# A change to a kernel

A Trainium2 kernel in raw Bass. Each change is traced through the code before it is run; then its result is given, and at the end why.

## The inputs

The reference program's inputs, by name, type and shape:

~~~text
x: float32 [4, 48, 256, 256]
L0_conv_w_hidden: float32 [288, 48, 1, 1]
L0_conv_b_hidden: float32 [288]
L0_conv_w_dw: float32 [288, 1, 3, 3]
L0_conv_b_dw: float32 [288]
L0_conv_gamma: float32 [96]
L0_conv_beta: float32 [96]
L0_conv_w_out: float32 [48, 96, 1, 1]
L0_conv_b_out: float32 [48]
L1_conv_w_in: float32 [288, 48]
L1_conv_w_dw: float32 [288, 1, 3, 3]
L1_conv_fft_mask: float32 [288, 1, 1, 8, 5]
L1_conv_w_out: float32 [48, 144]
L2_conv_w1_off: float32 [48, 48, 3, 3]
L2_conv_b1_off: float32 [48]
L2_conv_w2_off: float32 [4, 48, 1, 1]
L2_conv_b2_off: float32 [4]
L2_conv_w1_mod: float32 [48, 48, 3, 3]
L2_conv_b1_mod: float32 [48]
L2_conv_w2_mod: float32 [48, 48, 1, 1]
L2_conv_b2_mod: float32 [48]
L3_conv_w_in: float32 [192, 48]
L3_conv_w_dw: float32 [192, 1, 3, 3]
L3_conv_fft_w: float32 [48, 1, 1, 8, 5]
L3_conv_w_out: float32 [48, 96]
~~~

## The kernel

This version passes the check below. Parts that the changes do not touch are left out, as marked.

~~~python
import concourse.bass as bass
from concourse import mybir
from contextlib import ExitStack
import numpy as np
F32 = mybir.dt.float32
F32R = mybir.dt.float32r
I32 = mybir.dt.int32
ALU = mybir.AluOpType
ACT = mybir.ActivationFunctionType
AX = mybir.AxisListType
ds = bass.ds
C = 48
CP = C + 1
W = 256
WP = W + 2
GROUPS = 16
PATCH = 8
SROWS = 8
QROWS = 2
QPX = QROWS * W
NQ = SROWS // QROWS
NT = SROWS * W // 128
# ... lines 23 to 29 left out
    rows = [(c, 1, None) for c in range(CP)] + [(c, 0, None) for c in range(CP)]
# ... lines 31 to 43 left out
    for p, (c, _, _) in enumerate(stack_planes()):
# ... lines 45 to 48 left out
    rows = np.array([dy for _, dy, _ in stack_planes()])
# ... lines 50 to 105 left out
    at, where = 0, {}
# ... lines 107 to 116 left out
def allocators(nc, ctx, tag):
    def sb(name, shape, dt=F32):
        return ctx.enter_context(nc.sbuf_tensor(f"{tag}_{name}", shape, dt))
    def pb(name, shape=(128, 512)):
        return ctx.enter_context(nc.psum_tensor(f"{tag}_{name}", list(shape), F32))
    return sb, pb
def semaphores(env, tag, names):
    keys = [("all" if n == "turn" else tag, n) for n in names]
    for k in keys:
        if k not in env.sems:
            env.sems[k] = env.ctx.enter_context(env.nc.semaphore("_".join(k)))
    return [env.sems[k] for k in keys]
def planes(t, b, c0, cn, row, rows, col=0, cols=WP):
    return t[ds(b, 1), c0:c0 + cn, ds(row, rows), col:col + cols].rearrange("a c y x -> (a c) y x")
def shifted(t, b, c0, cn, row, dx):
    flat = t[ds(b, 1), c0:c0 + cn, :, :].rearrange("a c y x -> (a c) (y x)")
    return flat[:, ds(row * WP + dx, SROWS * WP)].rearrange("p (y x) -> p y x", x=WP)
def load_stack(eng, src, b, y, stack, rest, sem):
    for dx in range(3):
        for c, n in ((0, 16), (16, REST - 16)):
            eng.dma_start(rest[dx * REST + c:dx * REST + c + n, :, :], shifted(src, b, LOWC + c, n, y + 2, dx)).then_inc(sem, 16)
    for at, dy in ((0, 1), (CP, 0)):
# ... lines 139 to 147 left out
    for dx in range(3):
        for lo, hi, dy in ((0, CP, 1), (CP, 2 * CP, 0), (2 * CP, 128, 2)):
# ... lines 150 to 152 left out
    nc, B = env.nc, len(images)
# ... lines 154 to 157 left out
    env.fold_calls, env.fold_images = calls + 1, done + B
    with ExitStack() as ctx:
        sb, pb = allocators(nc, ctx, f"f{tag}{b0}")
# ... lines 161 to 205 left out
def credit(eng, *sems, n=1):
    for s in sems:
        eng.sem_inc(s, n * CREDIT)
def conv_pass(pe, out, ws, wr, xs, xr, q, lo, hi):
    r0 = QROWS * q
    for dx in range(3):
# ... lines 212 to 214 left out
        mm = pe.matmul(out, wr[i][0:NREST, lo:hi], xr[j][0:NREST, r0:r0 + QROWS, 0:W], start=False, stop=(i, j) == HALVES[-1])
    return mm
HALVES = ((0, 0), (0, 1), (1, 0))
# ... lines 218 to 223 left out
    for dx in range(3):
# ... lines 225 to 227 left out
    nc, S = env.nc, env.S
    with ExitStack() as ctx:
        sb, pb = allocators(nc, ctx, "st")
# ... lines 231 to 250 left out
def layer0(env, src, dst, p, b, boxes=None):
    nc, B, S = env.nc, env.B, env.S
    U = S // 2
    C2, C6 = 2 * C, 6 * C
    with ExitStack() as ctx:
        sb, pb = allocators(nc, ctx, f"a{b}")
# ... lines 257 to 277 left out
        p_f = [pb("p_f0"), pb("p_f1")]
        p_o, p_c, p_v, p_y = pb("p_o"), pb("p_c"), pb("p_v"), pb("p_y")
        (weights_loaded, fold_ready, folded, w_ready, loaded0, loaded1,
# ... lines 281 to 283 left out
         upper_done, lower_done) = semaphores(env, "a", [
# ... lines 285 to 287 left out
             "t1_ready", "t2_ready", "v_ready", "t3_ready", "y_ready", "res_ready", "stats_done",
             "turn", "cleared", "x_loaded0", "x_loaded1", "stored0", "stored1", "upper_done", "lower_done"])
# ... lines 290 to 295 stand in the diff
            for k in range(8):
                step(0, k, n0 + k, True, k >= 1, k >= 2, k >= 3)
# ... lines 298 to 307 left out
        with nc.Block() as block:
# ... lines 309 to 361 left out
            def _(pe):
# ... lines 363 to 367 left out
                def begin(n0):
                    pe.wait_ge(res_ready, n0)
                    pe.wait_ge(fold_ready, (b + 1) * 2)
                    pe.matmul(p_v[:, 0:C6], fold[:, 0:128], wh[:], start=True, stop=True).then_inc(folded, 1)
                    pe.matmul(p_y[0:NREST, 0:C6], fold[:, 128:NSTK], wh[:], start=True, stop=True).then_inc(folded, 1)
                    pe.wait_ge(w_ready, (b + 1) * 9)
                def conv_qk(k, n, half):
# ... lines 375 to 381 left out
                    for t in range(2):
                        dst_ = bank[:, t * 2 * C2:(t + 1) * 2 * C2]
                        for dx in range(3):
# ... lines 385 to 392 stand in the diff
                            pe.wait_ge(prod_ready, 2 * n - 1)
                        for i in range(2):
                            m = pe.matmul(banks[i][0:NPROD, 0:4 * C2], env.c("products")[64 * h:64 * h + 64, :],
                                          qk[k % 2][64 * h:64 * h + 64, :, i * C2:(i + 1) * C2], start=True, stop=True)
                        m.then_inc(f_ready, 1)
                def step(u, k, n, front, back, back2, back3):
# ... lines 399 to 421 left out
                    if back:
# ... lines 423 to 429 left out
                        conv_pass(pe, p_v[0:C2, :], ws, we, xs[(k - 1) % 2], xe[(k - 1) % 2], 0, 0, C2).then_inc(v_ready, 1)
                        pe.wait_ge(sq_ready, n)
                        pe.wait_ge(res_ready, n - 1)
                        for t in range(4):
# ... lines 434 to 440 stand in the diff
                            m = pe.matmul(p_o[0:C2, 128 * t:128 * t + 128], rs[:, t:t + 1].broadcast_to([128, C2]), env.c("ident"), start=True, stop=True)
# ... lines 442 to 444 left out
            def _(act):
# ... lines 446 to 451 stand in the diff
                        act.wait_ge(qk_ready, 2 * n + half + 1)
                        act.wait_ge(f_ready, 2 * (n - 1))
                        act.activation(qk[k % 2][:, 2 * half:2 * half + 2, :].rearrange("p t c -> p (t c)"),
                                       p_qk[half][:, 0:4 * C2], ACT.Copy).then_inc(qk_copied, 1)
# ... lines 456 to 467 left out
                    if back:
# ... lines 469 to 473 left out
                        act.activation(sd[:], p_y[:, 0:4], ACT.Sqrt, bias=env.eps[:, 0:1]).then_inc(sd_ready, 1)
                    if front:
                        for h in range(2):
                            act.wait_ge(f_ready, 2 * n + h + 1)
# ... lines 478 to 483 stand in the diff
                        act.activation(rb[:], p_o[0:C2, :], ACT.Copy).then_inc(rb_ready, 1)
# ... lines 485 to 489 left out
            def _(dve):
# ... lines 491 to 514 left out
                def step(u, k, n, front, back, back2, back3):
                    if back2:
# ... lines 517 to 522 left out
                        dve.scalar_tensor_tensor(out=rows, in0=p_y[0:CP, :].rearrange("p (y x) -> p y x", x=W), scalar=bo[:, 0:1],
                                                 in1=rows, op0=ALU.add, op1=ALU.add).then_inc(res_ready, 1)
                        dve.wait_ge(res_ready, n - 1)
                        q = n - n_first - 2
# ... lines 527 to 532 stand in the diff
                        dve.reciprocal(rs[:], sd[:]).then_inc(rs_ready, 1)
                    if front:
                        for h in range(2):
                            bank = p_f[1] if h == 0 else p_qk[1]
# ... lines 537 to 548 left out
                    if front:
                        dve.wait_ge(upper_done, 2 * n + 2)
                        dve.wait_ge(v_ready, n - 1)
# ... lines 552 to 569 stand in the diff
        x, xr, out = sb("x", [CP, SROWS, WP]), sb("xr", [CP, SROWS, WP]), sb("out", [CP, SROWS, WP])
        win, w = sb("win", [CP, NC]), sb("w", [CP, NC])
        fold = sb("fold", [CP, 128])
        dwc = sb("dwc", [112, 3, 9])
        diag = sb("diag", [112, sum(PE_TAPS), 112])
        mask40, mask = sb("mask40", [40, NC]), sb("mask", [128, NC])
        wo1, wo2 = sb("wo1", [96, CP]), sb("wo2", [112, CP])
# ... lines 577 to 587 stand in the diff
        (weights_loaded, zeroed, diag_ready, mask_mm, mask_ready, fold_ready, folded, w_ready,
         x_loaded, xt_ready, xr_loaded, in_ready, in_copied, f_ready, masked, inv_ready, z_ready, z_copied,
         zrow_ready, conv_ready, chain, acc_ready, gelu_ready, mul_ready, y_ready, res_ready,
         stats_done, out_free, stored, cleared, turn) = semaphores(env, "b", [
             "weights_loaded", "zeroed", "diag_ready", "mask_mm", "mask_ready", "fold_ready", "folded",
# ... lines 593 to 609 stand in the diff
                for t, v in ((win[:], p["win"]), (mask40[:], p["mask"]), (wo1[:], p["wo"][0:96, :]), (wo2[HI, :], p["wo"][96:144, :])):
                    sp.dma_start(t, v).then_inc(weights_loaded, 16)
                for g in range(3):
# ... lines 613 to 623 stand in the diff
                start(pool, out_free, 1)
                with pool.Fori(0, S1) as s:
                    pool.wait_ge(res_ready, (b * S1 + s + 2) * NQ)
# ... lines 627 to 632 left out
                    pool.sem_inc(out_free, 1)
                pool.dma_start(dst[b, :, 0, :], src[b, :, 0, :]).then_inc(cleared, 16)
                pool.dma_start(dst[b, :, H + 1:H + 9, :], src[b, :, H + 1:H + 9, :]).then_inc(cleared, 16)
# ... lines 636 to 669 stand in the diff
                            pe.wait_ge(in_copied, n * NT + t)
                            pe.matmul(p_in[:, 0:NC], xt[:, t, :], w[:], start=True, stop=True).then_inc(in_ready, 1)
# ... lines 672 to 675 left out
                        if front and 2 <= t < NT + 2:
                            k = t - 2
                            pe.wait_ge(masked, n * NT + k + 1)
                            if k % 4 == 0:
                                pe.wait_ge(z_copied, n * 12 + 3 * (k // 4))
                            for g in range(3):
# ... lines 682 to 739 stand in the diff
                                          ALU.mult).then_inc(diag_ready, 1)
                dve.wait_ge(mask_mm, b + 1)
# ... lines 742 to 801 stand in the diff
    R2 = 2 * C
    with ExitStack() as ctx:
        sb, pb = allocators(nc, ctx, f"i{b}")
# ... lines 805 to 808 left out
        acc = [sb(f"acc{i}", [128, 2, SROWS + 1, R2]) for i in range(2)]
# ... lines 810 to 817 left out
        CHAIN = 2 * (SROWS - 2)
# ... lines 819 to 821 left out
        def pipeline(eng, begin, step):
            n0, l0 = b * S + 2, b * (S // 2)
            begin(n0, l0 + 1)
            step(n0, 0, l0 + 1, True, True)
            with eng.Fori(0, S // 2 - 1) as u:
                step(n0 + u * 2 + 1, 1, l0 + u + 1, False, True)
                step(n0 + u * 2 + 2, 0, l0 + u + 2, False, True)
            step(n0 + S - 1, 1, l0 + S // 2, False, False)
# ... lines 830 to 862 left out
                def begin(n0, load):
                    pe.wait_ge(fold_ready, (b + 1) * 2)
                    pe.matmul(p_n[:, 0:CP], fold[:], env.c("ident")[0:CP, 0:CP], start=True, stop=True).then_inc(turned, 1)
                    pe.wait_ge(norm_ready, b + 1)
                    tokens(n0, 0, load)
# ... lines 868 to 894 left out
                def step(n, par, load, first, more):
                    if more:
                        halves(n + 1, 1 - par)
# ... lines 898 to 909 left out
                def begin(n0, load):
                    dve.wait_ge(p_ready, n0 * 4)
                    make_fold(dve, env, "c", b, fold[:], 128, fold_ready, b * 2)
                    dve.wait_ge(turned, b + 1)
                    dve.tensor_copy(norm[:], p_n[0:CP, 0:CP]).then_inc(norm_ready, 1)
                    halves(n0, 0)
# ... lines 916 to 941 left out
class Spill:
    def __init__(self, env):
        U = env.S // 2
        self.idx = env.nc.dram_tensor("spill_idx", [env.B, U, 128, 2 * NT * 4], I32, kind="Internal").ap()
        self.wt = env.nc.dram_tensor("spill_wt", [env.B, U, 128, 2 * NT * 16], F32, kind="Internal").ap()
        self.rec = env.nc.dram_tensor("spill_rec", [env.B, U, 128, 2 * NT * C], F32, kind="Internal").ap()
def layer2_front(env, src, p, spill, b):
    nc, S, H = env.nc, env.S, env.H
    U = S // 2
    TRAIN, MINP = 128.0, 2.0
    NS = 4 + C
    HT = NT // 2
    N2 = 2 * NT
    with ExitStack() as ctx:
        sb, pb = allocators(nc, ctx, f"c{b}")
# ... lines 957 to 969 left out
        pos, base = sb("pos", [128, N2, 2, 2]), sb("base", [128, N2, 2, 2])
# ... lines 971 to 973 left out
        at = sb("at", [128, N2, 2, 2])
        idxf = sb("idxf", [128, N2, 2, 2])
        idx = [sb(f"idx{i}", [128, N2 * 4], I32) for i in range(2)]
        wt = [sb(f"wt{i}", [128, N2, 4, 2, 2]) for i in range(2)]
# ... lines 978 to 988 left out
        def pipeline(eng, begin, step):
            n0, l0 = b * S + 2, b * U
            begin(n0)
            step(0, n0, 0, l0 + 1, True)
            step(0, n0 + 1, 1, l0 + 1, False)
            with eng.Fori(1, U) as u:
                step(u, n0 + u * 2, 0, l0 + u + 1, False)
                step(u, n0 + u * 2 + 1, 1, l0 + u + 1, False)
# ... lines 997 to 1035 left out
                def begin(n0):
                    pe.wait_ge(fold_ready, (b + 1) * 8)
                    for dx in range(3):
                        for k, dy in enumerate((1, 0, 2)):
                            mm = pe.matmul(p_g[0][:, 96 * dx:96 * dx + 96], folds[:, k, :], w1[:, 3 * dy + dx, :], start=(k == 0), stop=(k == 2))
                    mm.then_inc(folded, 1)
                    for dx in range(3):
                        mm = pe.matmul(p_g[1][0:NREST, 0:96], foldr[:, dx, :], w1[:, 6 + dx, :], start=(dx == 0), stop=(dx == 2))
                    mm.then_inc(folded, 1)
                    pe.wait_ge(w_ready, (b + 1) * 2)
# ... lines 1046 to 1053 left out
                def step(u, n, par, load, first):
                    pe.wait_ge(loaded[par], load * STACK_LOAD)
                    for q in range(NQ):
                        pe.wait_ge(gelu_ready, n * NQ + q - 1)
                        conv_full(pe, p_g[q % 2][0:96, :], wst, wrs, stack[par], rest[par], q, 0, 96).then_inc(conv_ready, 1)
                        if q:
                            second(n, par, q - 1)
                        elif not first:
                            second(n - 1, 1 - par, NQ - 1)
# ... lines 1063 to 1067 left out
                def step(u, n, par, load, first):
                    for q in range(NQ):
                        act.wait_ge(conv_ready, n * NQ + q + 1)
                        act.wait_ge(second_done, n * NQ + q - 1)
                        act.activation(act1[q % 2][:], p_g[q % 2][0:96, :], ACT.Gelu).then_inc(gelu_ready, 1)
# ... lines 1073 to 1081 left out
                def begin(n0):
                    make_fold(dve, env, "c", b, fold[:], NSTK, fold_ready, b * 8)
                    dve.wait_ge(fold_ready, b * 8 + 2)
                    for k in range(3):
                        dve.tensor_tensor(folds[:, k, :], fold[:, 0:128], env.c("block")[:, 128 * k:128 * k + 128], ALU.mult).then_inc(fold_ready, 1)
                        dve.tensor_tensor(foldr[:, k, :], fold[:, 128:NSTK], env.c("rblock")[:, NREST * k:NREST * k + NREST], ALU.mult).then_inc(fold_ready, 1)
                    dve.wait_ge(folded, 2 * (b + 1))
                    dve.tensor_copy(wst[:].rearrange("p d o -> p (d o)"), p_g[0][:, 0:288]).then_inc(w_ready, 1)
                    dve.tensor_copy(wrs[:], p_g[1][0:NREST, 0:96]).then_inc(w_ready, 1)
# ... lines 1091 to 1137 left out
                def take(n, par):
                    for h in range(2):
                        dve.wait_ge(second_done, n * NQ + 2 * h + 2)
                        at_ = NT * par + HT * h
                        dve.tensor_tensor(sub[:, at_:at_ + HT, :], p_s[par][h][:, 0:HT * NS].rearrange("p (t c) -> p t c", c=NS),
                                          b2[:].unsqueeze(1).broadcast_to([128, HT, NS]), ALU.add).then_inc(s_copied, 1)
# ... lines 1144 to 1156 left out
class Boxes:
    NB = 4
    def __init__(self, env, ctx, src, dst, table, spill, b):
        self.env, self.src, self.dst, self.spill, self.b = env, src, dst, spill, b
        self.flat = table.rearrange("x y c -> (x y c)").rearrange("(n o) -> n o", o=1)
        sb, _ = allocators(env.nc, ctx, f"e{b}")
# ... lines 1163 to 1165 left out
        self.wt = [sb(f"wt{i}", [128, NT * 16]) for i in range(2)]
        self.rec = [sb(f"rec{i}", [128, NT, C]) for i in range(2)]
        self.out = [sb(f"out{i}", [CP, SROWS, WP]) for i in range(2)]
# ... lines 1169 to 1177 stand in the diff
        self.n0 = b * (4 * env.S) + CREDIT
        self.U = env.S // 2
# ... lines 1180 to 1212 left out
    def gather(self, pool, lo, hi):
        with pool.Fori(lo // 2, hi // 2) as v:
            for i in range(2):
                pool.wait_ge(self.idx_loaded[i], (self.b * (self.U // 2) + v + 1) * 16)
                for k in range(8):
# ... lines 1218 to 1220 left out
                    for t in range(4):
                        for j in range(4):
                            at = (k * 4 + t) * 4 + j
                            pool.indirect_dma_start(out=self.got[k % 4][:, t, j * REC:(j + 1) * REC], out_offset=None, in_=self.flat,
                                                    in_offset=bass.IndirectOffsetOnAxis(ap=self.idx[i][:, at:at + 1], axis=0)
                                                    ).then_inc(self.gathered[k % 4][t // 2], 16)
# ... lines 1227 to 1255 stand in the diff
    def turn(self, pe, n, k, bank):
        pe.wait_ge(self.v_ready, n + 1)
        for t in range(4):
            mm = pe.matmul(bank[0:CP, 128 * t:128 * t + 128], self.val[k % 2][:, t, :], self.env.c("ident"), start=True, stop=True)
# ... lines 1260 to 1267 left out
        rows = self.out[i][:, QROWS * q:QROWS * (q + 1), 1:1 + W]
# ... lines 1269 to 1271 left out
def layer3(env, src, dst, p, b, boxes=None, half=0):
    nc, S = env.nc, env.S
    U = S // 2
    HID = 96
    NO = 2 * HID
    SLOTS = 8
    HT = NT // 2
    with ExitStack() as ctx:
        sb, pb = allocators(nc, ctx, f"d{b}")
# ... lines 1281 to 1292 left out
        g1 = [sb(f"g1{i}", [HID, QPX]) for i in range(2)]
# ... lines 1294 to 1307 left out
        loaded, x_loaded, stored = [loaded0, loaded1], [x_loaded0, x_loaded1], [stored0, stored1]
        first = b * S + 2
# ... lines 1310 to 1312 left out
        def pipeline(eng, begin, step):
            begin(first)
            for r in range(4):
                step(0, r, first + r, True, r > 0, True)
            if S > 8:
                with eng.Fori(1, S // 4 - 1) as v:
                    for r in range(4):
                        step(v, r, first + v * 4 + r, True, True, True)
            for r in range(4):
                step(S // 4 - 1, r, first + S - 4 + r, True, True, r < 3)
            step(S // 4, 0, first + S, False, True, False)
        def unit(v, r, j):
            return boxes.n0 + half * (4 * U) + v * 8 + (2 * r + j), 2 * r + j, v + half * (U // 2)
        with nc.Block() as block:
# ... lines 1327 to 1379 left out
                def begin(n0):
                    pe.wait_ge(fold_ready, (b + 1) * 2)
                    pe.matmul(p_1[0][:, 0:NO], fold[:, 0:128], win[:], start=True, stop=True).then_inc(folded, 1)
                    pe.matmul(p_2[0][0:NREST, 0:NO], fold[:, 128:NSTK], win[:], start=True, stop=True).then_inc(folded, 1)
                    pe.wait_ge(w_ready, (b + 1) * 8)
# ... lines 1385 to 1432 left out
                def begin(n0):
                    act.wait_ge(loaded0, (b * U + 1) * STACK_LOAD)
                    take_upper(0, n0 * NQ, 0)
# ... lines 1436 to 1456 left out
            def _(dve):
# ... lines 1458 to 1486 left out
                def step(v, r, n, front, back, more):
# ... lines 1488 to 1494 left out
                    def residual(h, j):
# ... lines 1496 to 1499 left out
                        rows = out[1 - k][:, :, c0:c0 + 64].rearrange("p y (t x) -> p t y x", x=16)
                        dve.tensor_tensor(rows, p_c[j][0:CP, :].rearrange("p (t y x) -> p t y x", y=SROWS, x=16), rows, ALU.add).then_inc(res_ready, 1)
                    for i in range(SLOTS):
                        if boxes and back and i == 0:
                            for j in range(2):
                                at, place, pair = unit(v, (r - 1) % 4, j)
# ... lines 1506 to 1512 stand in the diff
                            if i >= 4:
# ... lines 1514 to 1529 left out
def build(nc, where, xp, cst, out, **w):
    B, H = xp.shape[0], xp.shape[2] - 10
    env = Env()
    env.nc, env.B, env.S, env.H = nc, B, H // SROWS, H
    with ExitStack() as ctx:
        env.ctx = ctx
        const = ctx.enter_context(nc.sbuf_tensor("const", [128, cst.shape[1]], F32))
        env.sems, env.fold_calls, env.fold_images = {}, 0, 0
        env.box_stats = (env.S + 1) * SROWS
        env.stats = ctx.enter_context(nc.sbuf_tensor("stats", [CP, env.box_stats + env.S * NQ, 6], F32))
        env.norm = {t: [ctx.enter_context(nc.sbuf_tensor(f"{n}_{t}", [CP, B], F32)) for n in ("r", "nmr")] for t in "abcd"}
        env.eps = ctx.enter_context(nc.sbuf_tensor("eps", [128, 1], F32))
# ... lines 1542 to 1544 left out
        env.c = c
# ... lines 1546 to 1587 left out
def kernel(x, **inputs):
# ... lines 1589 to 1595 left out
    B, _, H, _ = x.shape
# ... lines 1597 to 1645 left out
~~~

## The check

Each version is built for the chip and then run in the instruction-level simulator with its race detector on. The run must end, and the outputs must be finite and agree with the reference within bounds. A version can fail by a data race, a semaphore race, a deadlock, NaN or inf, wrong values, a read of memory that it has not written, or a refusal by the build. The simulator fills memory that was never written with NaN and refuses most reads of bytes that still belong to an earlier tile. The race detector takes semaphore waits and drains, with what follows from them, as order. Queue order serves between TensorE's matmuls and transposes, except in the row-tile case below; on another engine it does not order a compute instruction's write after an earlier compute instruction's read, whatever the distance. It also counts as data races, when nothing orders them, two engines on one PSUM bank and 32-partition quadrant, reads included; two matmuls from different row tiles of one tiling mode into one bank and quadrant; and two Pool instructions in which different Q7 cores both read or both write the same 16 partitions, the cores being counted from each operand's start partition. A wait on an engine's compute instruction covers its earlier compute instructions. Most reads of SBUF or PSUM bytes last written under another tensor's name are refused, padding included.

## Change 1, to the kernel above

~~~diff
--- before.py
+++ after.py
@@ -290,6 +290,7 @@
         loaded, stored, x_loaded = [loaded0, loaded1], [stored0, stored1], [x_loaded0, x_loaded1]
         NLOAD = 6 + 12
         n_first = b * (4 * S) + CREDIT
+        spare = p_f[0][:, 4 * C2:4 * C2 + 64]
         def pipeline(eng, begin, step):
             n0 = b * (4 * S) + CREDIT
             begin(n0)
@@ -385,8 +386,10 @@
                             pe.matmul(dst_, st[:, row, dx + 128 * t:dx + 128 * t + 128], wst[:, dx, 0:2 * C2], start=(dx == 0), stop=False)
                         m = pe.matmul(dst_, rt[:, row, 128 * t:128 * t + 128], wrs[:, 0:2 * C2], start=False, stop=True)
                     m.then_inc(qk_ready, 1)
-                def transforms(n, k):
+                def transforms(n, k, back2):
                     pe.wait_ge(qk_copied, 2 * (n + 1))
+                    if boxes and back2:
+                        pe.wait_ge(boxes.weighted, n - 2 - 4 * S + 1)
                     for h in range(2):
                         banks = p_f if h == 0 else p_qk
                         if h == 0:
@@ -434,7 +437,7 @@
                             m = pe.matmul(p_y[:, t:t + 1], sq[:, 128 * t:128 * t + 128], env.c("mean96"), start=True, stop=True)
                         m.then_inc(var_ready, 1)
                     if front:
-                        transforms(n, k)
+                        transforms(n, k, back2)
                     if back:
                         pe.wait_ge(rs_ready, n)
                         for t in range(4):
@@ -446,6 +449,8 @@
                 if b == 0:
                     credit(act, o_copied, sq_ready, sd_ready, rb_ready, t2_ready)
                     credit(act, qk_copied, qh_copied, upper_done, n=2)
+                if boxes:
+                    boxes.weigh_credit(act)
                 act.wait_ge(weights_loaded, 16 * NLOAD * (b + 1))
                 def step(u, k, n, front, back, back2, back3):
                     def copy_qk(half):
@@ -478,6 +483,8 @@
                             act.wait_ge(prod_ready, 2 * n + h - 1)
                             bank = p_f[0] if h == 0 else p_qk[0]
                             act.activation(qh[:, h, :, :].rearrange("p t c -> p (t c)"), bank[0:NPROD, 0:4 * C2], ACT.Copy).then_inc(qh_copied, 1)
+                    if boxes and back:
+                        boxes.weigh(act, u if 1 <= k < 8 else u - 1, (k - 1) % 8, n - 1 - 4 * S, spare)
                     if back:
                         act.wait_ge(b_ready, n)
                         act.wait_ge(t1_ready, n - 1)
@@ -527,6 +534,8 @@
                         dve.bn_stats(env.stats[:, ds(q, 1), :].rearrange("p e k -> p (e k)"), rows).then_inc(stats_done, 1)
                     if boxes and back3:
                         boxes.residual(dve, (k - 3) % 8, n - 3 - 4 * S, p_c, u)
+                    if boxes and back2:
+                        boxes.blend(dve, u if 2 <= k < 8 else u - 1, (k - 2) % 8, n - 2 - 4 * S, spare)
                     if back:
                         dve.wait_ge(sd_ready, n)
                         dve.wait_ge(b_ready, n - 1)
@@ -552,18 +561,27 @@
                         r0 = QROWS * (k % 4)
                         lower(dve, xs[k % 2][1][:], stack[k // 4][:, r0:r0 + QROWS, :], xs[k % 2][0][:], lower_done)
                         lower(dve, xe[k % 2][1][:], rest[k // 4][:, r0:r0 + QROWS, 0:W], xe[k % 2][0][:], lower_done)
-                    if boxes and back2:
-                        boxes.blend(dve, u if 2 <= k < 8 else u - 1, (k - 2) % 8, n - 2 - 4 * S)
                 pipeline(dve, begin, step)
 def layer1(env, src, dst, p, b):
-    nc, B, S, H = env.nc, env.B, env.S, env.H
+    nc, S, H = env.nc, env.S, env.H
     S1 = S + 1
     NC = 304
+    PX = SROWS * W
     LO, M = (0, 96, 192), (96, 96, 112)
-    PE_TAPS = (4, 4, 3)
-    SLOTS = 20
-    CHAIN = NQ * sum(9 - t - 1 for t in PE_TAPS)
+    PE_TAPS = (3, 3, 2)
+    ORDER = (0, 2, 1)
+    SLOTS = 19
+    LINKS = [9 - PE_TAPS[g] - 1 for g in ORDER]
+    CHAIN = sum(LINKS)
     HI = slice(64, 112)
+    firsts = [(g, q) for g in ORDER for q in range(NQ)]
+    taps = [(i, k) for i, (g, q) in enumerate(firsts) for k in range(PE_TAPS[g])]
+    tap_slot = [j // 2 if j < 28 else 14 + j - 28 for j in range(len(taps))]
+    assert len(taps) == 32
+    take_slot = [1 + max(s for (j, _), s in zip(taps, tap_slot) if j == i) for i in range(len(firsts))]
+    link_slot = [6 + j for j in range(CHAIN)]
+    LATE = 16
+    assert link_slot[0] >= take_slot[3] and link_slot[LINKS[0]] >= take_slot[7] and link_slot[sum(LINKS[:2])] >= LATE
     with ExitStack() as ctx:
         sb, pb = allocators(nc, ctx, f"b{b}")
         xt = sb("xt", [CP, NT, 128])
@@ -577,11 +595,8 @@
         ys = [sb(f"ys{i}", [128, NC]) for i in range(2)]
         ym = [sb(f"ym{i}", [128, NC]) for i in range(2)]
         z = [[sb(f"z{i}{g}", [112, SROWS + 2, WP]) for g in range(3)] for i in range(2)]
-        zero = sb("zero", [112, 2, WP])
-        acc = [[sb(f"acc{i}{g}", [112, QPX]) for g in range(3)] for i in range(2)]
-        ga, gc = sb("ga", [96, QPX]), sb("gc", [112, QPX])
-        g1 = [sb(f"g1{i}", [96, QPX]) for i in range(2)]
-        g2 = [sb(f"g2{i}", [112, QPX]) for i in range(2)]
+        acc = [sb(f"acc{g}", [112, PX]) for g in range(3)]
+        ga, gc = sb("ga", [96, PX]), sb("gc", [112, PX])
         p_in, p_f, p_y = pb("p_in"), pb("p_f"), pb("p_y")
         p_z = [pb(f"p_z{g}") for g in range(3)]
         p_conv = [pb(f"p_conv{i}") for i in range(2)]
@@ -593,17 +608,20 @@
              "w_ready", "x_loaded", "xt_ready", "xr_loaded", "in_ready", "in_copied", "f_ready", "masked",
              "inv_ready", "z_ready", "z_copied", "zrow_ready", "conv_ready", "chain", "acc_ready",
              "gelu_ready", "mul_ready", "y_ready", "res_ready", "stats_done", "out_free", "stored", "cleared", "turn"])
+        first = b * S1 + 2
         def start(eng, sem, per_strip):
             if b == 0:
                 eng.sem_inc(sem, 2 * per_strip)
         def pipeline(eng, begin, step):
-            n0 = b * S1 + 2
-            begin(n0)
-            step(n0, 0, True, True, False)
-            with eng.Fori(0, S // 2) as u:
-                step(n0 + u * 2 + 1, 1, False, True, True)
-                step(n0 + u * 2 + 2, 0, False, True, True)
-            step(n0 + S1, 1, False, False, True)
+            begin(first)
+            step(first, 0, True, False, False, True)
+            step(first + 1, 1, True, True, False, True)
+            with eng.Fori(1, S // 2) as u:
+                step(first + u * 2, 0, True, True, True, True)
+                step(first + u * 2 + 1, 1, True, True, True, True)
+            step(first + S, 0, True, True, True, False)
+            step(first + S + 1, 1, False, True, True, False)
+            step(first + S + 2, 0, False, False, True, False)
         with nc.Block() as block:
             @block.sync
             def _(sp):
@@ -613,11 +631,11 @@
                     sp.dma_start(dwc[0:M[g], g, :], p["dw"][LO[g]:LO[g] + M[g], :]).then_inc(weights_loaded, 16)
                 with sp.Fori(0, S1) as s:
                     sp.wait_ge(xt_ready, b * S1 + s + 2)
+                    sp.sem_inc(turn, 1)
                     sp.dma_start(x[:], planes(src, b, 0, CP, s * SROWS + 1, SROWS)).then_inc(x_loaded, 16)
             @block.gpsimd
             def _(pool):
                 pool.memset(out[:], 0.0).then_inc(zeroed, 1)
-                pool.memset(zero[:], 0.0).then_inc(zeroed, 1)
                 for i in range(2):
                     for g in range(3):
                         pool.memset(z[i][g][:], 0.0).then_inc(zeroed, 1)
@@ -636,34 +654,35 @@
                 pool.wait_ge(cleared, 32 * (b + 1))
             @block.tensor
             def _(pe):
-                for sem, k in ((in_ready, NT), (f_ready, NT), (inv_ready, NT), (z_ready, 4), (conv_ready, 12), (y_ready, NQ)):
+                for sem, k in ((in_ready, NT), (f_ready, NT), (inv_ready, NT), (conv_ready, 12), (y_ready, NQ)):
                     start(pe, sem, k)
                 pe.wait_ge(weights_loaded, 16 * 7 * (b + 1))
                 pe.matmul(p_f[:, 0:NC], env.c("maskmap"), mask40[:], start=True, stop=True).then_inc(mask_mm, 1)
                 pe.wait_ge(mask_ready, b + 1)
                 pe.wait_ge(diag_ready, sum(PE_TAPS) * (b + 1))
                 def begin(n0):
-                    pe.wait_ge(res_ready, n0 * NQ)
                     pe.wait_ge(fold_ready, (b + 1) * 2)
                     pe.matmul(p_y[:, 0:NC], fold[:], win[:], start=True, stop=True).then_inc(folded, 1)
                     pe.wait_ge(w_ready, b + 1)
-                def step(n, par, first, front, back):
-                    m = n - 1
+                def step(n, par, front, mid, end, more):
+                    m, l = n - 1, n - 2
                     for t in range(SLOTS):
-                        if back and t < NT and t % 4 < 3:
-                            q, g = t // 4, t % 4
-                            i = 3 * q + g
-                            if t == 0:
-                                pe.wait_ge(z_copied, n * 12)
-                                pe.wait_ge(zrow_ready, n * 3)
-                            pe.wait_ge(acc_ready, m * 12 + i - 1)
-                            base = sum(PE_TAPS[:g])
-                            for k in range(PE_TAPS[g]):
+                        if mid:
+                            for (i, k), s in zip(taps, tap_slot):
+                                if s != t:
+                                    continue
+                                g, q = firsts[i]
+                                if i == k == 0:
+                                    pe.wait_ge(z_copied, n * 12)
+                                    pe.wait_ge(zrow_ready, n * 3)
+                                if k == 0:
+                                    pe.wait_ge(acc_ready, m * 12 + i - 1)
                                 dy, dx = divmod(k, 3)
-                                mm = pe.matmul(p_conv[i % 2][0:M[g], :], diag[0:M[g], base + k, 0:M[g]],
+                                mm = pe.matmul(p_conv[i % 2][0:M[g], :], diag[0:M[g], sum(PE_TAPS[:g]) + k, 0:M[g]],
                                                z[1 - par][g][0:M[g], QROWS * q + dy:QROWS * (q + 1) + dy, dx:dx + W],
                                                start=(k == 0), stop=(k == PE_TAPS[g] - 1))
-                            mm.then_inc(conv_ready, 1)
+                                if k == PE_TAPS[g] - 1:
+                                    mm.then_inc(conv_ready, 1)
                         if front and t < NT:
                             if t == 0:
                                 pe.wait_ge(xt_ready, n + 1)
@@ -682,58 +701,61 @@
                                 mm = pe.matmul(p_z[g][0:M[g], k % 4 * 128:k % 4 * 128 + 128], ym[k % 2][:, LO[g]:LO[g] + M[g]],
                                                env.c("idft"), start=True, stop=True)
                             mm.then_inc(inv_ready, 1)
-                        if back and t >= 6 and (t - 6) % 4 == 0:
-                            q = (t - 6) // 4
-                            pe.wait_ge(mul_ready, m * 8 + 2 * q + 2)
-                            pe.wait_ge(res_ready, m * NQ + q)
-                            pe.matmul(p_y[0:CP, :], wo1[:], g1[q % 2][:], start=True, stop=False)
-                            pe.matmul(p_y[0:CP, :], wo2[HI, :], g2[q % 2][HI, :], start=False, stop=True).then_inc(y_ready, 1)
+                        if end and 7 <= t < 11:
+                            q = t - 7
+                            pe.wait_ge(mul_ready, l * 2 + 2)
+                            pe.wait_ge(res_ready, l * NQ + q)
+                            pe.matmul(p_y[0:CP, :], wo1[:], ga[:, QPX * q:QPX * (q + 1)], start=True, stop=False)
+                            pe.matmul(p_y[0:CP, :], wo2[HI, :], gc[HI, QPX * q:QPX * (q + 1)], start=False, stop=True).then_inc(y_ready, 1)
                 pipeline(pe, begin, step)
             @block.scalar
             def _(act):
-                for sem, k in ((xt_ready, 1), (in_copied, NT), (z_copied, 12), (zrow_ready, 3), (gelu_ready, 8)):
+                for sem, k in ((xt_ready, 1), (in_copied, NT), (z_copied, 12), (zrow_ready, 3), (gelu_ready, 2)):
                     start(act, sem, k)
-                act.wait_ge(zeroed, 8 * (b + 1))
-                def step(n, par, first, front, back):
-                    m = n - 1
+                act.wait_ge(zeroed, 7 * (b + 1))
+                def turn_x(n):
+                    act.wait_ge(x_loaded, (n - 1) * 16)
+                    act.wait_ge(in_ready, n * NT)
+                    act.activation(xt[:].rearrange("p t (y x) -> p t y x", x=16),
+                                   x[:, :, 1:1 + W].rearrange("p y (t x) -> p t y x", x=16), ACT.Copy).then_inc(xt_ready, 1)
+                def step(n, par, front, mid, end, more):
+                    m, l = n - 1, n - 2
                     for t in range(SLOTS):
-                        if front and t == 0:
-                            act.wait_ge(x_loaded, (n - 1) * 16)
-                            act.wait_ge(in_ready, n * NT)
-                            act.activation(xt[:].rearrange("p t (y x) -> p t y x", x=16),
-                                           x[:, :, 1:1 + W].rearrange("p y (t x) -> p t y x", x=16), ACT.Copy).then_inc(xt_ready, 1)
-                            act.wait_ge(acc_ready, (n - 1) * 12)
-                            act.wait_ge(z_copied, n * 12)
-                            for g in range(3):
-                                rows = zero[0:M[g], :, :] if first else z[1 - par][g][0:M[g], SROWS:SROWS + 2, :]
-                                act.activation(z[par][g][0:M[g], 0:2, :], rows, ACT.Copy).then_inc(zrow_ready, 1)
                         if front and t < NT:
                             act.wait_ge(in_ready, n * NT + t + 1)
                             act.wait_ge(f_ready, n * NT + t - 1)
                             act.activation(ys[t % 2][:], p_in[:, 0:NC], ACT.Copy).then_inc(in_copied, 1)
+                        if end and t == 2:
+                            act.wait_ge(chain, l * CHAIN + sum(LINKS[:2]))
+                            act.wait_ge(y_ready, l * NQ)
+                            act.activation(gc[HI, :], acc[2][0:48, :], ACT.Gelu).then_inc(gelu_ready, 1)
+                        if front and t == 6:
+                            act.wait_ge(chain, m * CHAIN)
+                            act.wait_ge(z_copied, n * 12)
+                            for g in range(3):
+                                if not mid:
+                                    act.activation(z[par][g][0:M[g], 0:2, :], z[1 - par][g][0:M[g], 0:2, :], ACT.Copy).then_inc(zrow_ready, 1)
+                                else:
+                                    act.activation(z[par][g][0:M[g], 0:2, :], z[1 - par][g][0:M[g], SROWS:SROWS + 2, :], ACT.Copy).then_inc(zrow_ready, 1)
                         if front and t >= 6 and (t - 6) % 4 == 0:
                             j = (t - 6) // 4
                             act.wait_ge(inv_ready, n * NT + 4 * j + 4)
                             for g in range(3):
                                 act.activation(z[par][g][0:M[g], 2:2 + SROWS, 1 + 64 * j:65 + 64 * j].rearrange("p y (t x) -> p t y x", x=16),
                                                p_z[g][0:M[g], :].rearrange("p (t y x) -> p t y x", y=SROWS, x=16), ACT.Copy).then_inc(z_copied, 1)
-                        if back and 2 <= t < NT + 2 and t % 4 == 2:
-                            q = t // 4
-                            act.wait_ge(acc_ready, m * 12 + 3 * q + 1)
-                            act.wait_ge(mul_ready, m * 8 + 2 * q - 1)
-                            act.activation(ga[:], acc[q % 2][0][0:96, :], ACT.Gelu).then_inc(gelu_ready, 1)
-                        if back and t >= 4 and t % 4 == 0 and t <= NT:
-                            q = t // 4 - 1
-                            act.wait_ge(acc_ready, m * 12 + 3 * q + 3)
-                            act.wait_ge(mul_ready, m * 8 + 2 * q)
-                            act.activation(gc[HI, :], acc[q % 2][2][0:48, :], ACT.Gelu).then_inc(gelu_ready, 1)
-                pipeline(act, lambda n0: None, step)
+                        if mid and t == 12:
+                            act.wait_ge(chain, m * CHAIN + LINKS[0])
+                            act.wait_ge(y_ready, m * NQ)
+                            act.activation(ga[:], acc[0][0:96, :], ACT.Gelu).then_inc(gelu_ready, 1)
+                        if more and t == 16:
+                            turn_x(n + 1)
+                pipeline(act, turn_x, step)
             @block.vector
             def _(dve):
-                for sem, k in ((masked, NT), (chain, CHAIN), (acc_ready, 12), (mul_ready, 8), (res_ready, NQ), (stats_done, 8)):
+                for sem, k in ((masked, NT), (chain, CHAIN), (acc_ready, 12), (mul_ready, 2), (res_ready, NQ)):
                     start(dve, sem, k)
                 dve.wait_ge(weights_loaded, 16 * 7 * (b + 1))
-                dve.wait_ge(zeroed, 8 * (b + 1))
+                dve.wait_ge(zeroed, 7 * (b + 1))
                 for g in range(3):
                     for k in range(PE_TAPS[g]):
                         dve.tensor_scalar(diag[0:M[g], sum(PE_TAPS[:g]) + k, 0:M[g]], env.c("ident")[0:M[g], 0:M[g]], dwc[0:M[g], g, k:k + 1], None,
@@ -742,60 +764,70 @@
                 dve.tensor_copy(mask[:], p_f[:, 0:NC]).then_inc(mask_ready, 1)
                 dve.wait_ge(mask_ready, b + 1)
                 def begin(n0):
-                    dve.wait_ge(y_ready, n0 * NQ)
                     make_fold(dve, env, "b", b, fold[:], 128, fold_ready, b * 2)
                     dve.wait_ge(folded, b + 1)
                     dve.tensor_copy(w[:], p_y[0:CP, 0:NC]).then_inc(w_ready, 1)
-                def step(n, par, first, front, back):
-                    m = n - 1
-                    links = 0
+                def tap(g, k, q, rows, zt, a, more):
+                    dy, dx = divmod(k, 3)
+                    return dve.scalar_tensor_tensor(out=a, in0=zt[0:M[g], QROWS * q + dy:QROWS * q + rows + dy, dx:dx + W],
+                                                    scalar=dwc[0:M[g], g, k:k + 1], in1=more, op0=ALU.mult, op1=ALU.add)
+                def take(m, zt, i):
+                    g, q = firsts[i]
+                    dve.wait_ge(conv_ready, m * 12 + i + 1)
+                    if q == 0 and g != 1:
+                        dve.wait_ge(gelu_ready, (m - 1) * 2 + (1 if g == 0 else 2))
+                    a = acc[g][0:M[g], QPX * q:QPX * (q + 1)].rearrange("p (y x) -> p y x", x=W)
+                    tap(g, PE_TAPS[g], q, QROWS, zt[g], a, p_conv[i % 2][0:M[g], :].rearrange("p (y x) -> p y x", x=W)).then_inc(acc_ready, 1)
+                def link(m, zt, j):
+                    at = 0 if j < LINKS[0] else 1 if j < LINKS[0] + LINKS[1] else 2
+                    k = j - sum(LINKS[:at])
+                    g = ORDER[at]
+                    if k == 0:
+                        dve.wait_ge(acc_ready, m * 12 + 4 * at + 4)
+                    else:
+                        dve.wait_ge(chain, m * CHAIN + j)
+                    a = acc[g][0:M[g], :].rearrange("p (y x) -> p y x", x=W)
+                    tap(g, PE_TAPS[g] + 1 + k, 0, SROWS, zt[g], a, a).then_inc(chain, 1)
+                def step(n, par, front, mid, end, more):
+                    m, l = n - 1, n - 2
                     for t in range(SLOTS):
                         if front and 1 <= t <= NT:
                             k = t - 1
                             dve.wait_ge(f_ready, n * NT + k + 1)
                             dve.wait_ge(inv_ready, n * NT + k - 1)
                             dve.tensor_tensor(ym[k % 2][:], p_f[:, 0:NC], mask[:], ALU.mult).then_inc(masked, 1)
-                        if back and t < NT and t % 4 < 3:
-                            q, g = t // 4, t % 4
-                            i = 3 * q + g
-                            dve.wait_ge(conv_ready, m * 12 + i + 1)
-                            dve.wait_ge(gelu_ready, m * 8 + 2 * (q - 1))
-                            a = acc[q % 2][g][0:M[g], :].rearrange("p (y x) -> p y x", x=W)
-                            for k in range(PE_TAPS[g], 9):
-                                dy, dx = divmod(k, 3)
-                                if k > PE_TAPS[g]:
-                                    dve.wait_ge(chain, m * CHAIN + links)
-                                more = p_conv[i % 2][0:M[g], :].rearrange("p (y x) -> p y x", x=W) if k == PE_TAPS[g] else a
-                                ins = dve.scalar_tensor_tensor(out=a, in0=z[1 - par][g][0:M[g], QROWS * q + dy:QROWS * (q + 1) + dy, dx:dx + W],
-                                                               scalar=dwc[0:M[g], g, k:k + 1], in1=more, op0=ALU.mult, op1=ALU.add)
-                                if k < 8:
-                                    ins.then_inc(chain, 1)
-                                    links += 1
-                            ins.then_inc(acc_ready, 1)
-                        if back and t < NT and t % 4 == 3:
-                            q = t // 4
-                            dve.wait_ge(gelu_ready, m * 8 + 2 * q + 1)
-                            dve.wait_ge(acc_ready, m * 12 + 3 * q + 2)
-                            dve.wait_ge(y_ready, m * NQ + q - 1)
-                            dve.tensor_tensor(g1[q % 2][:], ga[:], acc[q % 2][1][0:96, :], ALU.mult).then_inc(mul_ready, 1)
-                        if back and t >= 5 and (t - 5) % 4 == 0 and t < NT + 3:
-                            q = (t - 5) // 4
-                            dve.wait_ge(gelu_ready, m * 8 + 2 * q + 2)
-                            dve.wait_ge(acc_ready, m * 12 + 3 * q + 3)
-                            dve.tensor_tensor(g2[q % 2][HI, :], gc[HI, :], acc[q % 2][2][HI, :], ALU.mult).then_inc(mul_ready, 1)
-                        if back and t >= 7 and (t - 7) % 4 == 0:
-                            q = (t - 7) // 4
-                            dve.wait_ge(y_ready, m * NQ + q + 1)
-                            if q == 0:
-                                dve.wait_ge(xr_loaded, (m - 1) * 16)
-                                dve.wait_ge(out_free, m)
-                            rows = out[:, QROWS * q:QROWS * (q + 1), 1:1 + W]
-                            dve.tensor_tensor(rows, p_y[0:CP, :].rearrange("p (y x) -> p y x", x=W),
-                                              xr[:, QROWS * q:QROWS * (q + 1), 1:1 + W], ALU.add).then_inc(res_ready, 1)
-                            dve.wait_ge(res_ready, m * NQ + q + 1)
-                            for r in range(QROWS):
-                                dve.bn_stats(env.stats[:, ds((m - 2 - b * S1) * SROWS + QROWS * q + r, 1), :].rearrange("p e k -> p (e k)"),
-                                             out[:, QROWS * q + r, 1:1 + W]).then_inc(stats_done, 1)
+                        if mid:
+                            for i, s in enumerate(take_slot):
+                                if s == t:
+                                    take(m, z[1 - par], i)
+                            for j, s in enumerate(link_slot):
+                                if s == t and s < LATE:
+                                    link(m, z[1 - par], j)
+                        if end:
+                            for j, s in enumerate(link_slot):
+                                if s == t + LATE:
+                                    link(l, z[par], j)
+                            if t == 4:
+                                dve.wait_ge(gelu_ready, l * 2 + 2)
+                                dve.wait_ge(chain, l * CHAIN + sum(LINKS[:2]))
+                                dve.tensor_tensor(gc[HI, :], gc[HI, :], acc[2][HI, :], ALU.mult).then_inc(mul_ready, 1)
+                            if t == 5:
+                                dve.wait_ge(gelu_ready, l * 2 + 1)
+                                dve.wait_ge(chain, (l + 1) * CHAIN)
+                                dve.tensor_tensor(ga[:], ga[:], acc[1][0:96, :], ALU.mult).then_inc(mul_ready, 1)
+                            if 8 <= t < 12:
+                                q = t - 8
+                                dve.wait_ge(y_ready, l * NQ + q + 1)
+                                if q == 0:
+                                    dve.wait_ge(xr_loaded, (l - 1) * 16)
+                                    dve.wait_ge(out_free, l)
+                                rows = out[:, QROWS * q:QROWS * (q + 1), 1:1 + W]
+                                dve.tensor_tensor(rows, p_y[0:CP, :].rearrange("p (y x) -> p y x", x=W),
+                                                  xr[:, QROWS * q:QROWS * (q + 1), 1:1 + W], ALU.add).then_inc(res_ready, 1)
+                                dve.wait_ge(res_ready, l * NQ + q + 1)
+                                for r in range(QROWS):
+                                    dve.bn_stats(env.stats[:, ds((l - first) * SROWS + QROWS * q + r, 1), :].rearrange("p e k -> p (e k)"),
+                                                 out[:, QROWS * q + r, 1:1 + W]).then_inc(stats_done, 1)
                 pipeline(dve, begin, step)
 def integral(env, src, table, b):
     nc, B, S, H = env.nc, env.B, env.S, env.H
@@ -1169,9 +1201,9 @@
         self.box = sb("box", [128, 4, C])
         self.val = [sb(f"val{i}", [128, 4, CP]) for i in range(2)]
         (self.halved, self.used, self.v_ready, self.y_ready, self.res_ready, self.stats_done, self.turn_sem, self.cleared,
-         aux0, aux1, x0, x1, s0, s1, idx0, idx1) = semaphores(env, "e", [
+         aux0, aux1, x0, x1, s0, s1, idx0, idx1, self.weighted, self.wt_copied) = semaphores(env, "e", [
              "halved", "used", "v_ready", "y_ready", "res_ready", "stats_done", "turn", "cleared",
-             "aux_loaded0", "aux_loaded1", "x_loaded0", "x_loaded1", "stored0", "stored1", "idx_loaded0", "idx_loaded1"])
+             "aux_loaded0", "aux_loaded1", "x_loaded0", "x_loaded1", "stored0", "stored1", "idx_loaded0", "idx_loaded1", "weighted", "wt_copied"])
         self.aux_loaded, self.x_loaded, self.stored, self.idx_loaded = [aux0, aux1], [x0, x1], [s0, s1], [idx0, idx1]
         sems = semaphores(env, "e", [f"gathered{i}" for i in range(2 * self.NB)])
         self.gathered = [sems[2 * i:2 * i + 2] for i in range(self.NB)]
@@ -1227,29 +1259,45 @@
     def clear(self, dve):
         if self.b == 0:
             credit(dve, self.used, self.v_ready, self.res_ready, self.stats_done)
-            credit(dve, self.halved, n=4)
+            credit(dve, self.weighted)
+            credit(dve, self.halved, n=3)
         for t in self.val:
             dve.memset(t[:], 0.0).then_inc(self.cleared, 1)
         for o in self.out:
             dve.memset(o[0:1, :, :], 0.0).then_inc(self.cleared, 1)
         dve.wait_ge(self.cleared, 4 * (self.b + 1))
-    def blend(self, dve, u, k, n):
+    def weigh(self, act, u, k, n, bank):
+        i, q = k // 4, k % 4
+        if q == 0:
+            act.wait_ge(self.aux_loaded[i], (self.b * self.U + u + 1) * 32)
+        act.wait_ge(self.weighted, n - 1)
+        act.activation(bank, self.wt[i][:, 64 * q:64 * q + 64], ACT.Copy).then_inc(self.wt_copied, 1)
+    def blend(self, dve, u, k, n, bank):
         i, q = k // 4, k % 4
         got, n4 = self.got[q], n * 4
         for h in range(2):
             dve.wait_ge(self.gathered[q][h], (self.b * self.env.S + u * 2 + i + 1) * 128)
         if q == 0:
             dve.wait_ge(self.aux_loaded[i], (self.b * self.U + u + 1) * 32)
+        if bank is None:
+            bank = self.wt[i][:, 64 * q:64 * q + 64]
+        else:
+            dve.wait_ge(self.wt_copied, n + 1)
         flat = got[:].rearrange("p t (k c) -> p (t k) c", c=C)
-        dve.tensor_tensor(flat, flat, self.wt[i][:, 64 * q:64 * q + 64].unsqueeze(2).broadcast_to([128, 64, C]), ALU.mult).then_inc(self.halved, 1)
+        dve.tensor_tensor(flat, flat, bank.unsqueeze(2).broadcast_to([128, 64, C]), ALU.mult).then_inc(self.weighted, 1)
+        dve.wait_ge(self.weighted, n + 1)
         for j, half in enumerate((8 * C, 4 * C, 2 * C)):
-            dve.wait_ge(self.halved, n4 + j + 1)
+            if j:
+                dve.wait_ge(self.halved, n * 3 + j)
             dve.tensor_tensor(got[:, :, 0:half], got[:, :, 0:half], got[:, :, half:2 * half], ALU.add).then_inc(self.halved, 1)
-        dve.wait_ge(self.halved, n4 + 4)
+        dve.wait_ge(self.halved, n * 3 + 3)
         dve.tensor_tensor(self.box[:], got[:, :, 0:C], got[:, :, C:2 * C], ALU.add).then_inc(self.used, 1)
         dve.wait_ge(self.used, n + 1)
         dve.wait_ge(self.y_ready, n - 1)
         dve.tensor_tensor(self.val[k % 2][:, :, 1:CP], self.box[:], self.rec[i][:, 4 * q:4 * q + 4, :], ALU.mult).then_inc(self.v_ready, 1)
+    def weigh_credit(self, act):
+        if self.b == 0:
+            credit(act, self.wt_copied)
     def first_credit(self, pe):
         if self.b == 0:
             credit(pe, self.y_ready)
@@ -1506,7 +1554,7 @@
                                 boxes.residual(dve, place, unit(v, r, j)[0] - 2, p_c[j], pair)
                         if boxes and front and i in (1, 5):
                             at, place, pair = unit(v, r, i // 4)
-                            boxes.blend(dve, pair, place, at)
+                            boxes.blend(dve, pair, place, at, None)
                         if back:
                             if i in (2, 4):
                                 scale(i // 2 - 1)
~~~

### Trace

1. Hunks in order.
 - layer0: new view `spare = p_f[0][:, 4*C2:4*C2+64]`, fp32 columns 384 to 447 of bank p_f[0].
 - PE `transforms` gains a wait on `boxes.weighted`.
 - ACT gains `weigh_credit` and `boxes.weigh`, which copies wt into `spare`.
 - DVE `blend` moves ahead of the rs work and reads its weights from `spare`.
 - layer1 constants: PE_TAPS (3,3,2), ORDER, 19 slots, CHAIN 16, tap, take and link tables.
 - layer1 buffers: `zero`, g1 and g2 go; acc becomes three [112,2048]; ga and gc become 2048 wide.
 - layer1 pipeline: three stages front, mid, end. SP gains `sem_inc(turn)`. `zeroed` counts 7. Starts for z_ready and stats_done go; begin waits on res_ready and y_ready go.
 - layer1 PE, ACT and DVE steps are rewritten.
 - Boxes: new semaphores weighted and wt_copied; halved counts 3 per unit; `weigh` is added; layer3 passes None.

2. layer1 tables. Taps number 12+8+12 = 32. Takes fall in slots 2,3,5,6,7,8,9,10,12,13,15,18. LINKS are 5,6,5, and link j has slot 6+j. Links 10 to 15 run in the end stage at t = 0 to 5. The asserts hold: 6>=6, 11>=10, 17>=16. Tap index reaches PE_TAPS+LINKS = 8 for every group, and eight rows plus dy stay within ten rows of z. The tables are consistent.

3. p_conv reuse. PE waits `acc_ready >= m*12+i-1`, which is take i-2. Group 2 begins at slot 3 and take 0 is at DVE slot 2. Group 4: slot 6, take 2 at slot 5. Group 10: slot 13, take 8 at slot 12. Group 11: slot 15, take 9 at slot 13. PE slot t always needs an earlier DVE slot, so no cycle forms there.

4. Does ACT overwrite z while links of strip l still read it? At t = 6 it waits `chain, m*CHAIN`. Credit is 32; with n = 4, m = 3, that is 48, met once strip 2's sixteen links are done at DVE t = 5. PE reads of that strip precede its takes through conv_ready, and the last links wait for those takes. Strip first copies z[1] rows 0:2, zeroed by Pool; ACT's rewrite one step later waits for `z_copied, n*12`, covering that read. `zeroed` is 1+6 = 7. Closed.

5. Accumulators, where DVE writes after its own reads. gc's multiply at t = 4 reads acc[2]; take 4 rewrites acc[2] at t = 7. Between them, at t = 5, `dve.wait_ge(chain, (l + 1) * CHAIN)` waits for link 15, issued after that multiply, so it is covered. The ga multiply at t = 5 reads acc[1]; link 1 at t = 7 waits for link 0, issued at t = 6, so take 8 at t = 12 is ordered. acc[0] is guarded by gelu (m-1)*2+1.

6. gelu order is ga(s) as 2s+1 in step s+1, then gc(s) as 2s+2 in step s+2; the waits agree. ga(m) waits y_ready m*4, so PE has finished strip l. PE's y at t = 7 to 10 needs res of the previous quarter, at DVE t = 8 to 10, which needs the y issued one slot earlier. The out rewrite follows chain waits at slot 13 that cover bn_stats. turn_x at t = 16 needs in_ready (n+1)*16, met at PE slot 15. The last strip goes through mid at first+S+1 and end at first+S+2.

7. The printed layer1 buffers come to about 150 KB per partition, and the net growth is about 13 KB; const and stats are not fully visible, so no exact total exists. Users of stats_done or turn in the omitted lines are not visible and are not guessed at.

8. Boxes counts. weighted starts at CREDIT and unit w raises it to w+1. halved starts at 3*CREDIT; the waits n*3+1, n*3+2 and n*3+3 fit. wt_copied reaches w+1 after weigh(w). An ACT fp32 write into PSUM and a DVE read with one PSUM input are legal, and columns 384 to 447 fit the bank.

9. `spare` is a single buffer. Who holds weigh(w) back until blend(w-1) has read it? ACT says `act.wait_ge(self.weighted, n - 1)`. For w = 10 this asks for 9, which blend(8) supplies. blend(9), still reading `spare`, would make it 10. The wait is one short of protecting one buffer, so the order must come from elsewhere.

10. Steady steps. In layer0 step n, ACT weighs w = n-1-4S and DVE blends w-1 = n-2-4S. PE `transforms(n)` waits `weighted >= n-2-4S+1`, which is blend(w-1). ACT, under `if front`, waits `f_ready, 2*n+h+1` from those transforms before weigh. So with front true, the blend's read precedes the weigh's write. PE's write to p_f[0] also follows blend(w-1), and ACT's own p_f[0] copy comes before weigh. Closed for front steps only.

11. Drain step. The epilogue lines are omitted, but back trails front by one step, so after the last front step one step has front false and back, back2 true. With n = n0+4S, ACT skips the f_ready waits and PE skips transforms. ACT weighs the last unit w, with only weighted >= w-1. DVE blends w-1 in this same step.

12. Can another ACT wait order them? The Sqrt before weigh depends on PE's var matmuls, which wait `res_ready, n - 1`. DVE makes that increment in its back2 section, before `boxes.blend`. The next printed DVE work, rs, waits for `sd_ready`, ACT's Sqrt of this step, so nothing ACT waited on before that Sqrt can depend on rs. Between Sqrt and weigh stands only the `if front` block, which is skipped. b_ready and t1_ready are waited after weigh. Hence blend(w-1)'s multiply reading `spare` and weigh(w) writing it have no order in either direction: blend(w-1) waits only for wt_copied w.

13. Both touch the same bytes of p_f[0] on all 128 partitions. The Trainium skill's PSUM page also makes ACT and DVE on one bank and quadrant a collision. The detector follows ordering, so timing need not be unlucky.

14. Weighing. layer1 closes on its printed lines. The missing order in layer0's drain step exists on every schedule once an earlier image's boxes run beside layer0. Wrong values could follow, but the unordered access is met first. The forecast is a data race on `spare`.

Verdict before the run: it fails with a data race (chance of passing: 12 in 100).

### Result

The version failed with a data race.

~~~text
PsumBankConflict: PSUM bank conflict (core 0): Activation WRITE(a1_p_f0) and the earlier DVE READ(a1_p_f0) both use PSUM bank 2, partitions 0-31, and nothing orders them: the earlier instruction is DVE instruction #7069 and engine Activation is only synchronized with DVE instructions through #7067.
Prior Instruction I-14616 : DVE TensorTensor wait:S[e_wt_copied]>=135 out=[dt.float32@e0_got2_set:[[3072, 128], [1, 3072]]] in=[dt.float32@e0_got2_set:[[3072, 128], [1, 3072]], dt.float32@a1_p_f0_set+384:[[512, 128], [1, 64], [0, 48]]] op=AluOpType.mult  update:S[e_weighted]++1
Current Instruction I-13261 : ACT Activation wait:S[e_weighted]>=134 out=[dt.float32@a1_p_f0_set+384:[[512, 128], [1, 64]]] in=[dt.float32@e0_wt1_set+192:[[256, 128], [1, 64]], 0, 1, 0] func=ActivationFunctionType.Copy  update:S[e_wt_copied]++1
~~~

## Trying a fix

Steps 9 to 12 found this fault: `weigh` for unit 135 waits `e_weighted` 134, while DVE #7069, the multiply of `blend` for unit 134, still reads `spare` in `a1_p_f0`. The wait must ask for `n`, 135, which that multiply supplies.

~~~diff
--- before.py
+++ after.py
@@ -1271,5 +1271,5 @@
         if q == 0:
             act.wait_ge(self.aux_loaded[i], (self.b * self.U + u + 1) * 32)
-        act.wait_ge(self.weighted, n - 1)
+        act.wait_ge(self.weighted, n)
         act.activation(bank, self.wt[i][:, 64 * q:64 * q + 64], ACT.Copy).then_inc(self.wt_copied, 1)
     def blend(self, dve, u, k, n, bank):
~~~

The multiply for unit n-1 raises `weighted` to n, so each rewrite of `spare` now follows its last read. The first unit is met by the initial credit. Front steps already had this order through `transforms`. In the drain step DVE's blend stands before its wait on `sd_ready` and needs only the previous `weigh`, so a cycle is unlikely. The rest of image 1, with layer1 and layer3, may still hide a fault. Chance of passing: 83 in 100.

The patched version passed the check.

The run confirms that the one line cures the race with no more order than one buffer needs; the patched version was not run on a chip. Where front is false, `weigh` now waits for the multiply of the preceding `blend`, not for the additions after it. The forecast's "needs only the previous `weigh`" is false: `blend` also waits on `gathered`, on `y_ready` and, where q is 0, on `aux_loaded`.

## Why change 1 failed

The deciding rule is that two engines on one bank and quadrant need an order; the check's text and the PSUM page of the Trainium skill both state it. Before the change `blend` took its weights from `self.wt` in SBUF, and ACT wrote no `spare`, so neither touched `p_f[0]` for them. A chip would be exposed too: by that page an overlap raises `PSUM_COLLISION` and spoils data (not run).

The trace in hindsight. The forecast was right. Step 9 decided it by finding the wait one short; steps 10 to 12, which hold but for the last clause of step 12, showed that front steps are ordered through PE and that the drain step is not. That clause, "waits only for wt_copied w", is false: before its multiply `blend` also waits on `gathered`. The conclusion of the step stands, as the message shows. Step 11 rested on left-out epilogue lines; the message supports it, since offset 192 in `wt1` is the last place of eight. Step 12 passed over left-out ACT lines before the Sqrt; the message, with ACT synchronized only through #7067, settles that nothing there reaches #7069. For layer1, the patched version passes with its code unchanged, which settles the doubts of step 7 for the simulator.

To carry over. When a single buffer passes between two engines, check that the writer's wait counts the read of the immediately preceding unit. If another engine's waits supply that order, check every step in which they are skipped, such as the drain step here.
